# A change to a kernel

A Trainium2 kernel in Tile for eight cores. Each change is traced through the code before it is run; then its result is given, and at the end why.

## The inputs

From the reference program:

~~~python
kernel_name = 'mk_audio_tower_d1_tok_audfeat768_r4_b19ad9'
~~~

The reference program's inputs, by name, type and shape, before any split over the cores:

~~~text
x: bfloat16 [32, 125, 192]
L0_tok_w: bfloat16 [192, 1]
L0_tok_b: bfloat16 [1]
L0_attn_w_qkv: bfloat16 [576, 192]
L0_attn_b_qkv: bfloat16 [576]
L0_attn_w_proj: bfloat16 [192, 192]
L0_attn_b_proj: bfloat16 [192]
L0_attn_sw_qkv: bfloat16 [576]
L0_attn_sw_proj: bfloat16 [192]
L0_attn_s_a1: bfloat16 [1]
L0_attn_s_attn: bfloat16 [1]
L0_attn_s_a2: bfloat16 [1]
L0_attn_s_a3: bfloat16 [1]
L0_ffn_scale: bfloat16 [192]
L0_ffn_gate_w: bfloat16 [16, 192]
L0_ffn_gate_b: bfloat16 [16]
L0_ffn_w1: bfloat16 [16, 192, 384]
L0_ffn_b1: bfloat16 [16, 384]
L0_ffn_w2: bfloat16 [16, 192, 192]
L0_ffn_b2: bfloat16 [16, 192]
~~~

## The kernel

This version passes the check below.

~~~python
import contextlib
import ml_dtypes
import numpy as np
import concourse.bass as bass
from concourse import mybir
BF = mybir.dt.bfloat16
F16 = mybir.dt.float16
F32 = mybir.dt.float32
I8 = mybir.dt.int8
I16 = mybir.dt.int16
U16 = mybir.dt.uint16
I32 = mybir.dt.int32
ALU = mybir.AluOpType
ACT = mybir.ActivationFunctionType
AX = mybir.AxisListType
NB, N, C, KEEP = 4, 125, 192, 88
H, DH = 12, 16
E, TOPK, INTER = 16, 4, 192
G, GB = 2, 2
T = GB * KEEP
HW = 96
NT = -(-GB * H * KEEP // 128)
C0 = 0.35815147
QOFF = 192.0
ALPHA, LIMIT, EPS = 1.702, 7.0, 1e-5
SILU_CAP = ALPHA * LIMIT / (1.0 + float(np.exp(-ALPHA * LIMIT)))
def input_shard_spec():
    return {"x": (("core_a", "core_b", "hbm"), None, None)}
class Plan:
    SAME, CROSS, HOLD = 0.14, 0.2, 0.03
    def __init__(self):
        self.ops = []
        self.up_last = None
        self.first_up = 1 << 30
        self.started = False
    def add(self, eng, dur, deps, fn, prio, ready=0.0, after=None):
        self.ops.append((eng, dur, list(deps), fn, prio, ready, after))
        return len(self.ops) - 1
    def order(self):
        ops = self.ops
        tail = [0.0] * len(ops)
        for i in reversed(range(len(ops))):
            for d in ops[i][2]:
                tail[d] = max(tail[d], tail[i] + ops[i][1])
        free, end, todo, out = {}, {}, set(range(len(ops))), []
        while todo:
            cand = []
            for i in todo:
                eng, dur, deps, _, prio, ready, after = ops[i]
                if any(d not in end for d in deps) or (after and after[0] not in end):
                    continue
                t = max(ready, free.get(eng, 0.0))
                for d in deps:
                    t = max(t, end[d] + (self.SAME if ops[d][0] == eng else self.CROSS))
                if after:
                    t = max(t, end[after[0]] + after[1])
                cand.append((t, i))
            t0, i0 = min(cand)
            eng = ops[i0][0]
            t, i = min(
                ((t, i) for t, i in cand if ops[i][0] == eng and t <= t0 + self.HOLD),
                key=lambda c: (ops[c[1]][4], -tail[c[1]], c[1]),
            )
            end[i] = free[eng] = t + ops[i][1]
            todo.remove(i)
            out.append((t, i))
        out.sort(key=lambda c: (c[0], c[1]))
        return out, end
    def emit(self, filler, warm_from):
        out, end = self.order()
        pe = None
        for t, i in out:
            if self.ops[i][0] == "E":
                if pe is not None and t > warm_from and not self.started:
                    for _ in range(int((t - max(pe, warm_from)) * 0.5 / 0.185)):
                        filler()
                pe = end[i]
                self.started = self.started or i == self.first_up
            self.ops[i][3]()
def kernel(tc, ins, outs):
    nc = tc.nc
    out = outs[0]
    x = ins["x"]
    V, S, P, PE = nc.vector, nc.scalar, nc.gpsimd, nc.tensor
    def const(name, arr, dt):
        np_dt = {BF: ml_dtypes.bfloat16, F32: np.float32}[dt]
        return nc.inline_tensor(np.ascontiguousarray(arr).astype(np_dt), name=name)
    negt = np.where(np.arange(N)[None, :] < np.arange(N)[:, None], -1e-30, 0.0)
    headmask = np.zeros((128, 6))
    for h in range(6):
        headmask[16 * h : 16 * h + 16, h] = 1
    linone = np.zeros((2, E * INTER))
    linone[1] = 1
    f32pack = np.zeros((128, 128 + N + 6))
    f32pack[:, :128] = np.eye(128)
    f32pack[:N, 128 : 128 + N] = negt
    f32pack[:, 128 + N :] = headmask
    d_f32 = const("c_f32", f32pack, F32)
    d_iota = const("c_iota", np.broadcast_to(np.arange(KEEP), (N, KEEP)), BF)
    d_ones = const("c_ones", np.ones((1, 4 * T)), BF)
    d_onesf = const("c_onesf", np.ones((1, 4 * T)), F32)
    d_linone = const("c_linone", linone.reshape(1, -1), BF)
    with (
        tc.sbuf_pool(name="const", bufs=1) as cp,
        tc.sbuf_pool(name="work", bufs=1) as wpool,
        tc.sbuf_pool(name="moe", bufs=6) as mp,
        tc.psum_pool(name="ps0", bufs=3) as pp0,
        tc.psum_pool(name="ps1", bufs=3) as pp1,
        tc.psum_pool(name="acc", bufs=1) as ap_,
    ):
        head = contextlib.ExitStack()
        hp = head.enter_context(tc.sbuf_pool(name="head", bufs=1))
        marks = {}
        def after(a, b):
            info = mybir.DependencyInfo(mybir.DependencyClass.NoSync, mybir.DependencyReason.DATA)
            tc.add_manual_dep(a.ins, b.ins.name, info, reason="issue order")
        flip = [0]
        def ps(shape, dt=F32, name="ps", g=None):
            if g is None:
                flip[0] ^= 1
                g = flip[0]
            return (pp0, pp1)[g].tile(shape, dt, name=name, tag="ps")
        blk = contextlib.ExitStack()
        blk.enter_context(tc.block(schedule_with_timeline_sim=True))
        xs = hp.tile([N, NB, C], BF, name="xs")
        nc.sync.dma_start(xs[:], x.rearrange("b t c -> t b c"))
        wtok = hp.tile([N, C], BF, name="wtok")
        nc.scalar.dma_start(wtok[:], ins["L0_tok_w"].rearrange("c o -> o c").broadcast_to([N, C]))
        scal = cp.tile([128, 5], BF, name="scal")
        nc.scalar.dma_start(scal[:, 4:5], ins["L0_tok_b"][None, :].broadcast_to([128, 1]))
        cf = cp.tile([128, 128 + N + 6], F32, name="cf")
        nc.sync.dma_start(cf[:], d_f32[:])
        identf = cf[:, 0:128]
        negT = cf[0:N, 128 : 128 + N]
        hmask = cf[:, 128 + N :]
        pcol = hp.tile([HW, 2, 8], BF, name="pcol")
        fsc = cp.tile([HW, 2], BF, name="fsc")
        col = lambda ap: ap.rearrange("(k p) -> p k", p=HW)
        pm = lambda ap: ap.rearrange("(p k) -> p k", p=HW)
        wr = hp.tile([HW, 8, C], BF, name="wr")
        nc.sync.dma_start(wr[:, 0:6, :], ins["L0_attn_w_qkv"].rearrange("(p k) c -> p k c", p=HW))
        xnT = cp.tile([HW + 1, 2, NB * KEEP], BF, name="xnT")
        iota = hp.tile([N, KEEP], BF, name="iota")
        with nc.allow_non_contiguous_dma(reason="small parameter columns"):
            nc.scalar.dma_start(pcol[:, 0, 0:6], pm(ins["L0_attn_sw_qkv"]))
            nc.scalar.dma_start(iota[:], d_iota[:])
            nc.sync.dma_start(xnT[HW : HW + 1], d_ones[:].rearrange("o (z t) -> o z t", z=2))
            nc.scalar.dma_start(pcol[:, 0, 6:8], pm(ins["L0_attn_sw_proj"]))
            P.dma_start(scal[:, 0:1], ins["L0_attn_s_a1"][None, :].broadcast_to([128, 1]))
            P.dma_start(pcol[:, 1, 0:6], pm(ins["L0_attn_b_qkv"]))
            P.dma_start(scal[:, 2:3], ins["L0_attn_s_a2"][None, :].broadcast_to([128, 1]))
            P.dma_start(pcol[:, 1, 6:8], pm(ins["L0_attn_b_proj"]))
            P.dma_start(scal[:, 1:2], ins["L0_attn_s_attn"][None, :].broadcast_to([128, 1]))
            P.dma_start(scal[:, 3:4], ins["L0_attn_s_a3"][None, :].broadcast_to([128, 1]))
        nc.sync.dma_start(wr[:, 6:8, :], ins["L0_attn_w_proj"].rearrange("(p k) c -> p k c", p=HW))
        S.preload_act_table_set("natural_log_exp_and_others")
        Q = [cp.tile([HW, 2 * 1360], BF, name=f"Q{g}") for g in range(G)]
        VB = [cp.tile([KEEP, GB, 12 * HW], F16, name=f"VB{g}") for g in range(G)]
        ohp = hp.tile([N, NB, 3 * KEEP], BF, name="ohp")
        xlT = cp.tile([HW, 2, NB * KEEP], BF, name="xlT")
        oT = cp.tile([HW + 1, G, 2, T], BF, name="oT")
        tT = cp.tile([HW + 1, G, 2, T], BF, name="tT")
        tF = cp.tile([HW + 1, G, 2, T], F32, name="tF")
        epst = cp.tile([128, 4], F32, name="epst")
        V.memset(epst[:, 3:4], 128.0)
        V.memset(epst[:, 0:1], EPS)
        V.memset(epst[:, 1:2], 2.0**-40)
        V.memset(epst[:, 2:3], EPS * EPS)
        V.memset(ohp[:, :, 0:KEEP], 0.0)
        V.memset(ohp[:, :, 2 * KEEP :], 0.0)
        V.memset(VB[0][:], 0.0)
        for c0, c1 in ((528, 672), (1200, 1360), (1888, 2032), (2560, 2624)):
            V.memset(Q[0][:, c0:c1], 0.0)
        hz = cp.tile([128, 512], BF, name="hz")
        V.memset(hz[:], 0.0)
        acc = lambda name: ap_.tile([128, 2, 512], F32, name=name, tag="acc")
        def heat(w, src, n, behind=None):
            hot = acc("hot")
            for _ in range(n):
                i = PE.matmul(hot[:, 1, 0 : src.shape[-1]], lhsT=w, rhs=src, start=True, stop=True)
                if behind is not None:
                    after(i, behind)
        sf = cp.tile([128, 5], F32, name="sf")
        V.tensor_copy(sf[:, 4:5], scal[:, 4:5])
        sc = hp.tile([N, NB], F32, name="sc")
        tmp = hp.tile([N, NB, C], F32, name="tmp")
        for b in range(NB):
            V.tensor_tensor_reduce(
                tmp[:, b, :], xs[:, b, :], wtok[:], 1.0, sf[0:N, 4:5], ALU.mult, ALU.add, sc[:, b : b + 1]
            )
        rank = hp.tile([N, NB], F32, name="rank")
        scB_ = ps([N, NB, N], F32, "scB")
        for b in range(NB):
            PE.transpose(scB_[:, b, :], sc[:, b : b + 1].broadcast_to([N, N]), identf[0:N, 0:N])
        swf = cp.tile([HW, 8], F32, name="swf")
        rsw = cp.tile([HW, 8], F32, name="rsw")
        V.tensor_copy(swf[:], pcol[:, 0, :])
        V.reciprocal(rsw[:], swf[:])
        st = hp.tile([N, NB, 6], F32, name="st")
        mv = hp.tile([N, NB, 2], F32, name="mv")
        rstd = hp.tile([N, NB], F32, name="rstd")
        nbias = hp.tile([N, NB], F32, name="nbias")
        xnf = hp.tile([N, NB, C], F32, name="xnf")
        xh = hp.tile([N, NB, C], BF, name="xh")
        xl = hp.tile([N, NB, C], BF, name="xl")
        for b in range(NB):
            V.bn_stats(st[:, b, :], xs[:, b, :])
            V.bn_aggr(mv[:, b, :], st[:, b, :])
        S.activation(rstd[:], mv[:, :, 1], ACT.Ln, bias=epst[0:N, 0:1])
        S.activation(rstd[:], rstd[:], ACT.Exp, scale=-0.5)
        V.scalar_tensor_tensor(nbias[:], mv[:, :, 0], -1.0, rstd[:], ALU.mult, ALU.mult)
        for b in range(NB):
            P.tensor_scalar(xnf[:, b, :], xs[:, b, :], rstd[:, b : b + 1], nbias[:, b : b + 1], ALU.mult, ALU.add)
        V.tensor_copy(sf[:, 0:4], scal[:, 0:4])
        rs = cp.tile([128, 4], F32, name="rs")
        V.reciprocal(rs[:], sf[:, 0:4])
        identb = cp.tile([128, 128], BF, name="identb")
        V.tensor_copy(identb[:], identf)
        identh = cp.tile([128, 128], F16, name="identh")
        P.tensor_copy(identh[:], identf)
        for b in range(NB):
            V.scalar_tensor_tensor(
                tmp[:, b, 0:N], scB_[:, b, :], sc[:, b : b + 1], negT, ALU.subtract, ALU.is_gt, accum_out=rank[:, b : b + 1]
            )
            V.tensor_scalar(ohp[:, b, KEEP : 2 * KEEP], iota[:], rank[:, b : b + 1], None, ALU.is_equal)
        for g in range(G):
            gs = slice(g * GB, g * GB + GB)
            S.copy(xh[:, gs], xnf[:, gs])
            V.tensor_tensor(xl[:, gs], xnf[:, gs], xh[:, gs], ALU.subtract)
        w8 = hp.tile([HW, 8, C], I8, name="w8")
        wi = hp.tile([HW, 8, 2, HW + 1], BF, name="wi")
        wt = cp.tile([HW + 1, 2, 4 * C], BF, name="wt")
        bsw = cp.tile([HW, 8], F32, name="bsw")
        def quant(k0, k1):
            ks_ = slice(k0, k1)
            for j in range(k0, k1):
                S.activation(w8[:, j, :], wr[:, j, :], ACT.Copy, scale=rsw[:, j : j + 1])
                if j % 2:
                    V.tensor_copy(
                        wi[:, j - 1 : j + 1, :, 0:HW], w8[:, j - 1 : j + 1, :].rearrange("p j (z c) -> p j z c", z=2)
                    )
            V.tensor_tensor(bsw[:, ks_], pcol[:, 1, ks_], rsw[:, ks_], ALU.mult)
            if k0:
                V.tensor_scalar(bsw[:, ks_], bsw[:, ks_], rs2[0:HW], None, ALU.mult)
            V.tensor_copy(wi[:, ks_, 0, HW], bsw[:, ks_])
            V.tensor_tensor(wi[:, ks_, 1, HW], bsw[:, ks_], wi[:, ks_, 0, HW], ALU.subtract)
            n = k1 - k0
            for z in range(2):
                pw_ = ps([HW + 1, n, HW], BF, "pw")
                for j in range(n):
                    PE.transpose(pw_[:, j, :], wi[:, k0 + j, z, :], identb[0:HW, 0:HW])
                dst = wt[:, z, k0 * HW : k1 * HW].rearrange("c (p k) -> c p k", k=n)
                src = pw_[:].rearrange("c k p -> c p k")
                if z:
                    V.tensor_copy(dst, src)
                else:
                    S.copy(dst, src)
        quant(0, 6)
        heat(hz[:, 0:128], hz[:], 16)
        s1, sa, s2, s3 = (sf[:, i : i + 1] for i in range(4))
        rs1, rsa, rs2, rs3 = (rs[:, i : i + 1] for i in range(4))
        dv = cp.tile([128, 28], F32, name="dv")
        iv = cp.tile([128, 3], I32, name="iv")
        cell = lambda i: dv[:, i : i + 1]
        def ts(*a):
            P.tensor_scalar(*a, ALU.mult, ALU.mult)
        ts(cell(0), s1, s1, 0.25)
        ts(cell(0), cell(0), rsa, 1.0)
        cq = cell(0)
        ts(cell(1), rsa, 0.6931, 1.0)
        ts(cell(2), rsa, 0.96963238 / C0, 1.0)
        ts(cell(3), rsa, rsa, 1.0 / C0)
        ts(cell(20), sa, 64.0, 1.0)
        ks = cell(20)
        ts(cell(19), s1, rs2, 0.5)
        osc = cell(19)
        swq = cp.tile([HW, 4], BF, name="swq")
        with nc.allow_non_contiguous_dma(reason="small parameter columns"):
            nc.scalar.dma_start(swq[:], col(ins["L0_attn_sw_qkv"][0 : 2 * C]))
        scl = cp.tile([HW, 4], F32, name="scl")
        ts(scl[:], swq[:], rs1[0:HW], 1.0)
        i_gx = []
        hs = cp.tile([KEEP, G, 2, C], BF, name="hs")
        for g in range(G):
            gt = slice(g * T, g * T + T)
            ph_ = ps([HW, 2, T], F32, "gxh")
            pl_ = ps([HW, 2, T], F32, "gxl")
            for z in range(2):
                for i in range(GB):
                    b = g * GB + i
                    for dst, src in ((ph_, xh), (pl_, xl)):
                        i_ = PE.matmul(
                            dst[:, z, i * KEEP : i * KEEP + KEEP],
                            lhsT=src[:, b, z * HW : z * HW + HW],
                            rhs=ohp[:, b, KEEP : 2 * KEEP],
                            start=True,
                            stop=True,
                        )
            i_gx.append(i_)
            S.copy(xnT[0:HW, :, gt], ph_[:])
            V.tensor_copy(xlT[:, :, gt], pl_[:])
        def gather_h(g):
            pz = ps([KEEP, 2, C], F32, "gh")
            for z in range(2):
                for i in range(GB):
                    b = g * GB + i
                    o = KEEP * (1 - i) + z
                    PE.matmul(
                        pz[:, z, :], lhsT=ohp[:, b, o : o + 2 * KEEP - z : 2], rhs=xs[:, b, :], start=i == 0, stop=i == GB - 1
                    )
            S.copy(hs[:, g], pz[:])
        V.tensor_copy(dv[:, 21:24], dv[:, 1:4])
        V.tensor_copy(iv[:], dv[:, 1:4])
        V.tensor_copy(dv[:, 4:7], iv[:])
        V.tensor_tensor(cell(7), cell(1), cell(4), ALU.is_gt)
        V.tensor_tensor(dv[:, 8:10], dv[:, 2:4], dv[:, 5:7], ALU.is_lt)
        V.tensor_tensor(cell(10), cell(4), cell(7), ALU.add)
        V.tensor_tensor(dv[:, 11:13], dv[:, 5:7], dv[:, 8:10], ALU.subtract)
        n0_, bI, cI = cell(10), cell(11), cell(12)
        V.reciprocal(cell(13), n0_)
        ts(cell(14), cell(13), -1.0, 1.0)
        nrx0 = cell(14)
        P.tensor_scalar(cell(15), cell(13), 0.5, QOFF - 0.5, ALU.mult, ALU.add)
        qoff = cell(15)
        ts(cell(16), n0_, -30.0, 1.0)
        negL = cell(16)
        ts(cell(17), bI, 0.5, 1.0)
        ts(cell(18), cell(17), cell(17), -1.0)
        P.tensor_tensor(cell(18), cell(18), cI, ALU.add)
        ts(cell(18), cell(18), ks, ks)
        cc = cell(18)
        ts(cell(17), cell(17), ks, 1.0)
        P.tensor_scalar(cell(24), n0_, 256.0, 1.0, ALU.min, ALU.mult)
        n0I = cp.tile([128, 128], BF, name="n0I")
        P.tensor_scalar(n0I[:], identf, cell(24), 1.0, ALU.mult, ALU.mult)
        ts(cell(25), cell(24), ks, -QOFF)
        P.tensor_tensor(cell(17), cell(17), cell(25), ALU.add)
        bh = cell(17)
        rsc = hp.tile([KEEP, 2, C], BF, name="rsc")
        nc.scalar.dma_start(rsc[:, 0, :], ins["L0_attn_sw_qkv"][None, 2 * C : 3 * C].broadcast_to([KEEP, C]))
        nc.scalar.dma_start(rsc[:, 1, :], ins["L0_attn_sw_proj"][None, :].broadcast_to([KEEP, C]))
        rsf = cp.tile([KEEP, 2, C], F32, name="rsf")
        ts(rsf[:, 0, :], rsc[:, 0, :], rs1[0:KEEP], 1.0)
        ts(rsf[:, 1, :], rsc[:, 1, :], rs3[0:KEEP], s2[0:KEEP])
        for c0, c1 in ((528, 672), (1200, 1360), (1888, 2032), (2560, 2624)):
            P.memset(Q[1][:, c0:c1], 0.0)
        P.memset(VB[1][:], 0.0)
        gw = cp.tile([E, 2, HW + 1], BF, name="gw")
        fs1 = cp.tile([HW + 1, 2], F32, name="fs1")
        gwT = cp.tile([HW + 1, 2, E], F32, name="gwT")
        w1t = cp.tile([HW + 1, 2, 2, E * INTER], BF, name="w1t")
        w2 = cp.tile([128, 24, C], BF, name="w2")
        b2t = cp.tile([E, C], BF, name="b2t")
        def moe_weights():
            quant(6, 8)
            with nc.allow_non_contiguous_dma(reason="small parameter columns"):
                nc.sync.dma_start(gw[:, :, 0:HW], ins["L0_ffn_gate_w"].rearrange("e (z c) -> e z c", z=2))
                nc.sync.dma_start(gw[:, 0, HW : HW + 1], ins["L0_ffn_gate_b"][:, None])
                nc.sync.dma_start(fsc[:], col(ins["L0_ffn_scale"]))
            nc.sync.dma_start(oT[HW : HW + 1], d_ones[:].rearrange("o (g z t) -> o g z t", g=2, z=2))
            nc.sync.dma_start(tT[HW : HW + 1], d_ones[:].rearrange("o (g z t) -> o g z t", g=2, z=2))
            nc.sync.dma_start(tF[HW : HW + 1], d_onesf[:].rearrange("o (g z t) -> o g z t", g=2, z=2))
            P.memset(gw[:, 1, HW : HW + 1], 0.0)
            P.memset(fs1[:], 1.0)
            P.tensor_copy(fs1[0:HW], fsc[:])
            w1 = ins["L0_ffn_w1"].rearrange("e (z c) (s f) -> s z c e f", s=2, z=2)
            v1 = lambda ap: ap.rearrange("p (e f) -> p e f", f=INTER)
            for q in range(2):
                sl = slice(8 * q, 8 * q + 8)
                for s in range(2):
                    for z in range(2):
                        nc.sync.dma_start(v1(w1t[0:HW, z, s, :])[:, sl, :], w1[s, z, :, sl, :])
                if q == 0:
                    b1 = ins["L0_ffn_b1"].rearrange("e (s f) -> s e f", s=2)
                    nc.sync.dma_start(w1t[HW : HW + 1, 0].rearrange("p s (e f) -> p s e f", f=INTER), b1[None])
                    nc.sync.dma_start(w1t[HW : HW + 1, 1], d_linone[:].rearrange("o (s f) -> o s f", s=2))
            nc.sync.dma_start(b2t[:], ins["L0_ffn_b2"][:])
            nc.sync.dma_start(w2[:], ins["L0_ffn_w2"].rearrange("e i h -> (e i) h").rearrange("(k p) h -> p k h", p=128))
            gT = ps([HW + 1, 2, E], BF, "gT")
            for z in range(2):
                PE.transpose(gT[:, z, :], gw[:, z, :], identb[0:E, 0:E])
            V.tensor_tensor(gwT[:], gT[:], fs1[:, :, None].broadcast_to([HW + 1, 2, E]), ALU.mult)
        res = [cp.tile([KEEP, 2, C], BF, name=f"res{g}") for g in range(G)]
        fwT = [cp.tile([E, T], BF, name=f"fwT{g}") for g in range(G)]
        fwD = [nc.dram_tensor(f"fwD{g}", [E, T], BF) for g in range(G)]
        base_ = [None] * G
        warm = cp.tile([128, 1], F32, name="warm")
        D = [{} for _ in range(G)]
        def wtile(g, shape, dt, name, tag=None):
            return wpool.tile(list(shape), dt, name=f"{name}_{g}", tag=f"{tag or name}_{g}")
        def qkv(g):
            g0 = g * T
            qk = [ps([HW, 2, T], F32, "pqk", g=g) for _ in range(2)]
            for j in range(2):
                for zo in range(2):
                    c0 = j * C + zo * HW
                    mm = [(wt[:, zi, c0 : c0 + HW], xnT[:, zi, g0 : g0 + T]) for zi in range(2)]
                    mm += [(wt[0:HW, zi, c0 : c0 + HW], xlT[:, zi, g0 : g0 + T]) for zi in range(2)]
                    for k, (l, r) in enumerate(mm):
                        PE.matmul(qk[j][:, zo, :], lhsT=l, rhs=r, start=k == 0, stop=k == 3)
            q8 = wtile(g, [HW, 2, 2, T], I8, "q8")
            for j in range(2):
                for zo in range(2):
                    jz = 2 * j + zo
                    if j == 0:
                        S.activation(q8[:, j, zo, :], qk[j][:, zo, :], ACT.Copy, scale=scl[:, jz : jz + 1])
                    else:
                        V.tensor_scalar(q8[:, j, zo, :], qk[j][:, zo, :], scl[:, jz : jz + 1], None, ALU.mult)
            kT = wtile(g, [HW, 2, T], BF, "kT")
            P.tensor_copy(kT[:], q8[:, 1])
            src = q8[:, 0].rearrange("p z (b t) -> p z b t", t=KEEP)
            for h in (4, 5, 0, 1, 2, 3):
                o = KEEP * h
                dst = Q[g][:].rearrange("p (z w) -> p z w", w=1360)[:, :, 0:1344]
                dst = dst.rearrange("p z (b v) -> p z b v", v=672)[:, :, :, o : o + KEEP]
                if h < 4:
                    V.tensor_scalar(dst, src, hmask[0:HW, h : h + 1], None, ALU.mult)
                else:
                    P.tensor_scalar(dst, src, hmask[0:HW, h : h + 1], 1.0, ALU.mult, ALU.mult)
            D[g]["kT"] = kT
        def scores(g):
            kT = D[g]["kT"]
            t16 = wtile(g, [128, NT, KEEP], I16, "t16")
            contrib = [[] for _ in range(NT)]
            for i in range(GB):
                for zo in range(2):
                    ts0 = (1056 * i + 528 * zo) // 128
                    for k in range(5):
                        c0 = 1344 * zo + 640 * i + 128 * k
                        contrib[ts0 + k].append((Q[g][:, c0 : c0 + 128], kT[:, zo, KEEP * i : KEEP * i + KEEP]))
            for t0, n in ((0, 4), (4, 4), (8, 5), (13, 4)):
                pss = ps([128, 5, KEEP], F32, "pss", g=g)
                for k in range(n):
                    cl = contrib[t0 + k]
                    for ci, (l, r) in enumerate(cl):
                        PE.matmul(pss[:, k, :], lhsT=l, rhs=r, start=ci == 0, stop=ci == len(cl) - 1)
                S.activation(t16[:, t0 : t0 + n, :], pss[:, 0:n, :], ACT.Relu, bias=epst[:, 3:4], scale=cq)
            tl = lambda name, dt=BF, shape=(128, NT, KEEP), tag=None: wtile(g, shape, dt, name, tag)
            d = D[g]
            d["t16"] = t16
            d["m1"] = tl("m1", I16, (128, NT, 44))
            d["m2"] = tl("m2", I16, (128, NT, 22))
            d["mx"] = tl("mx", I16, (128, NT))
            d["mx4"] = tl("mx4", BF, (128, NT, 4))
            d["xi"] = tl("xi")
            d["q"] = tl("q")
            d["pb"] = tl("pb", I16)
            d["y2"] = tl("y2", F32)
            d["e"] = tl("e", F16)
            d["zz"] = t16.bitcast(F16) if hasattr(t16, "bitcast") else t16[:].bitcast(F16)
            d["sm"] = tl("sm", F32, (128, NT))
            d["si4"] = tl("si4", F16, (128, NT, 4))
            d["lw"] = d["y2"]
        def values(g):
            g0 = g * T
            pv = ps([KEEP, GB, C], F32, "pv", g=g)
            for i in range(GB):
                c0 = g0 + i * KEEP
                mm = [(xnT[:, zi, c0 : c0 + KEEP], wt[:, zi, 2 * C : 3 * C]) for zi in range(2)]
                mm += [(xlT[:, zi, c0 : c0 + KEEP], wt[0:HW, zi, 2 * C : 3 * C]) for zi in range(2)]
                for k, (l, r) in enumerate(mm):
                    PE.matmul(pv[:, i, :], lhsT=l, rhs=r, start=k == 0, stop=k == 3)
            v8 = wtile(g, [KEEP, GB, C], I8, "v8")
            vb = VB[g]
            def spread():
                for zo in range(2):
                    blk = vb[:, :, zo * 576 : zo * 576 + 576]
                    src = v8[:, :, zo * HW : zo * HW + HW].rearrange("p b (h d) -> p b h d", d=16)
                    dst = blk[:, :, 0:560].rearrange("p b (h w) -> p b h w", w=112)[:, :, :, 0:16]
                    P.tensor_copy(dst, src[:, :, 0:5, :])
                    P.tensor_copy(blk[:, :, 560:576], src[:, :, 5, :])
            def place(ready, prio):
                i = plan.add(
                    "V", 0.47, [], lambda: V.tensor_tensor(v8[:], pv[:], rsf[:, None, 0, :].broadcast_to([KEEP, GB, C]), ALU.mult), prio, ready
                )
                D[g]["hold"]["ptdone"] = [plan.add("P", 0.85, [i], spread, prio)]
            D[g]["hold"]["place"] = place
        v4 = lambda ap: ap.rearrange("p n (a c) -> p n a c", c=4)
        flat = lambda ap: ap.rearrange("p n m -> p (n m)")
        def softmax(g, n0, n1, t_ready, prio):
            n = n1 - n0
            d = {k: v[:, n0:n1] for k, v in D[g].items() if k not in ("kT", "hold")}
            h_ = D[g]["hold"]
            b4 = lambda m: m[:, :, None, :].broadcast_to([128, n, 22, 4])
            t, m1, m2, mx, mx4, xi, q, pb = (d[k] for k in ("t16", "m1", "m2", "mx", "mx4", "xi", "q", "pb"))
            e, m3, m4 = d["e"], m1.bitcast(F16), m2.bitcast(F16)
            w, ra, y = xi.bitcast(F16), q.bitcast(U16), e
            half = n * KEEP // 2
            hold2 = {}
            f = n / 8
            if "PT" not in h_:
                h_["PT"] = wtile(g, [KEEP, NT * 128], F16, "PT")
            PT = h_["PT"]
            def chain(dep, *steps, ready=0.0):
                for eng, dur, fn in steps:
                    dep = plan.add(eng, dur, [dep] if dep is not None else [], fn, prio, ready)
                return dep
            c = chain(
                None,
                ("V", 0.25 * f, lambda: V.tensor_tensor(m1, t[:, :, 0:44], t[:, :, 44:88], ALU.max)),
                ("V", 0.16 * f, lambda: V.tensor_tensor(m2, m1[:, :, 0:22], m1[:, :, 22:44], ALU.max)),
                ("V", 0.25 * f, lambda: V.tensor_reduce(mx, m2, AX.X, ALU.max)),
                ("V", 0.1, lambda: V.tensor_scalar(mx4, mx[:, :, None].broadcast_to([128, n, 4]), 255.0, None, ALU.min)),
                ("V", 0.43 * f, lambda: V.tensor_tensor(v4(xi), v4(t), b4(mx4), ALU.subtract)),
                ("V", 0.31 * f, lambda: V.tensor_scalar(xi, xi, negL, 0.0, ALU.max, ALU.min)),
                ("A", 0.87 * f, lambda: S.activation(q, xi, ACT.Identity, bias=qoff, scale=nrx0)),
                ready=t_ready,
            )
            def rem():
                pr = hold2["r"] = acc("pr")
                for k in range(2):
                    cs = slice(k * half, k * half + half)
                    PE.matmul(pr[:, k, 0:half], lhsT=identb[:], rhs=flat(xi)[:, cs], start=True, stop=False)
                    PE.matmul(pr[:, k, 0:half], lhsT=n0I[:], rhs=flat(q)[:, cs], start=False, stop=True)
            def square():
                S.activation(
                    flat(d["y2"]).rearrange("p (k c) -> p k c", k=2), hold2["r"][:, :, 0:half], ACT.Square, bias=bh, scale=ks
                )
            c2 = chain(
                c,
                ("E", 0.65 * f, rem),
                ("A", 0.85 * f, square),
                ("P", 0.81 * f, lambda: P.tensor_scalar(d["zz"], d["y2"], 1.0, cc, ALU.mult, ALU.add)),
            )
            c3 = plan.add("P", 0.74 * f, [c], lambda: P.tensor_scalar(pb, q, -128.0, 16256.0 + 128.0 * QOFF, ALU.mult, ALU.add), prio + 0.1)
            c = plan.add("V", 0.44 * f, [c2, c3], lambda: V.tensor_tensor(e, d["zz"], pb.bitcast(BF), ALU.mult), prio)
            c = chain(
                c,
                ("V", 0.25 * f, lambda: V.tensor_tensor(m3, e[:, :, 0:44], e[:, :, 44:88], ALU.add)),
                ("V", 0.16 * f, lambda: V.tensor_tensor(m4, m3[:, :, 0:22], m3[:, :, 22:44], ALU.add)),
                ("V", 0.25 * f, lambda: V.tensor_reduce(d["sm"], m4, AX.X, ALU.add)),
                ("V", 0.12, lambda: V.reciprocal(d["sm"], d["sm"])),
                ("V", 0.1, lambda: V.tensor_scalar(d["si4"], d["sm"][:, :, None].broadcast_to([128, n, 4]), 2.0**14, None, ALU.mult)),
                ("V", 0.44 * f, lambda: V.tensor_tensor(v4(w), v4(e), b4(d["si4"]), ALU.mult)),
                ("A", 0.76 * f, lambda: S.activation(d["lw"], w, ACT.Ln, scale=2.0**-14, bias=epst[:, 1:2])),
                ("A", 0.67 * f, lambda: S.activation(ra, d["lw"], ACT.Exp, scale=-1.0)),
            )
            cx = c
            c = chain(
                c,
                ("V", 0.25 * f, lambda: V.tensor_scalar(y, ra, 4.0 / 3.0, None, ALU.mult)),
                ("V", 0.25 * f, lambda: V.tensor_scalar(pb.bitcast(U16), y.bitcast(U16), 0x7C00, 0x7C00, ALU.bitwise_and, ALU.bitwise_xor)),
            )
            outs_ = []
            for t0 in range(0, n, 8):
                m = min(8, n - t0)
                hold = {}
                def tr(t0=t0, m=m, hold=hold):
                    pt = hold["pt"] = ps([KEEP, 8, 128], F16, "pt", g=g)
                    for k in range(m):
                        PE.transpose(pt[:, k, :], pb[:, t0 + k, :].bitcast(F16), identh[:])
                def cp_(t0=t0, m=m, hold=hold):
                    dst = PT[:, (n0 + t0) * 128 : (n0 + t0 + m) * 128].rearrange("p (n c) -> p n c", c=128)
                    (S.copy if n0 == g else V.tensor_copy)(dst, hold["pt"][:, 0:m, :])
                i = plan.add("E", 0.06 * m, [c], tr, prio)
                if n0 == g:
                    outs_.append(plan.add("A", 0.9, [i], cp_, prio))
                else:
                    outs_.append(plan.add("V", 0.6 if m == 8 else 0.13, [i], cp_, prio))
            h_.setdefault("ptdone", []).extend(outs_)
            h_.setdefault("expdone", []).append(cx)
        def mix(g, prio):
            h_ = D[g]["hold"]
            PT, vb = h_["PT"], VB[g]
            o8 = wtile(g, [HW, 2, T], I8, "o8")
            a8 = wtile(g, [KEEP, 2, C], I8, "a8")
            h1 = wtile(g, [KEEP, 2, C], F32, "h1")
            st2 = wtile(g, [KEEP, 2, 6], F32, "st2")
            mv2 = wtile(g, [KEEP, 2, 2], F32, "mv2")
            h_["h1"], h_["mv2"] = h1, mv2
            h_["sm2"] = wtile(g, [KEEP, 4, 2], F32, "sm2")
            h_["tn"] = wtile(g, [KEEP, 2, C], F32, "tn")
            def av():
                po = h_["po"] = ps([HW, 2, T], F32, "po", g=g)
                for i in range(GB):
                    for h in range(12):
                        r0 = i * 1056 + h * 88
                        PE.matmul(
                            po[:, h // 6, KEEP * i : KEEP * i + KEEP],
                            lhsT=vb[:, i, h * HW : h * HW + HW],
                            rhs=PT[:, r0 : r0 + 88],
                            start=h % 6 == 0,
                            stop=h % 6 == 5,
                        )
            def proj():
                pj = h_["pj"] = ps([KEEP, 2, C], F32, "pj", g=g)
                for z in range(2):
                    for zi in range(2):
                        PE.matmul(
                            pj[:, z, :], lhsT=oT[:, g, zi, z::2], rhs=wt[:, zi, 3 * C : 4 * C], start=zi == 0, stop=zi == 1
                        )
            A = lambda eng, dur, deps, fn: plan.add(eng, dur, deps, fn, prio)
            i = A("E", 1.17, h_["ptdone"], av)
            i = A("A", 0.44, [i], lambda: S.activation(o8[:], h_["po"][:], ACT.Copy, scale=osc[0:HW]))
            i = A("V", 0.25, [i], lambda: V.tensor_copy(oT[0:HW, g], o8[:]))
            i = A("E", 0.38, [i], proj)
            i = A("V", 0.47, [i], lambda: V.tensor_tensor(a8[:], h_["pj"][:], rsf[:, None, 1, :].broadcast_to([KEEP, 2, C]), ALU.mult))
            i = A("V", 0.53, [i], lambda: V.scalar_tensor_tensor(h1[:], a8[:], s3[0:KEEP], hs[:, g], ALU.mult, ALU.add))
            j = []
            for k in range(2):
                b_ = A("V", 0.27, [i], lambda k=k: V.bn_stats(st2[:, k, :], h1[:, k, :]))
                j.append(A("V", 0.08, [b_], lambda k=k: V.bn_aggr(mv2[:, k, :], st2[:, k, :])))
            h_["stat"] = j
        def rstd_act(g, prio):
            h_ = D[g]["hold"]
            tsc, r1, _, _ = (h_["sm2"][:, k, :] for k in range(4))
            var = h_["mv2"][:, :, 1]
            i = plan.add("A", 0.19, h_["stat"], lambda: S.activation(tsc, var, ACT.Ln, scale=1.0 + EPS, bias=epst[0:KEEP, 2:3]), prio)
            i = plan.add("A", 0.12, [i], lambda: S.activation(tsc, tsc, ACT.Exp, scale=-0.5), prio)
            j = plan.add("A", 0.19, h_["stat"], lambda: S.activation(r1, var, ACT.Ln, bias=epst[0:KEEP, 0:1]), prio + 0.2)
            j = plan.add("A", 0.12, [j], lambda: S.activation(r1, r1, ACT.Exp, scale=-0.5), prio + 0.2)
            h_["tsc"], h_["r1"] = i, j
        def rstd_newton(g, prio):
            h_ = D[g]["hold"]
            var = h_["mv2"][:, :, 1]
            vv = wtile(g, [KEEP, 2, 2], F32, "vv")
            ri = wtile(g, [KEEP, 2, 2], I32, "ri")
            nw = wtile(g, [KEEP, 2, 2], F32, "nw")
            rr = h_["sm2"][:, 0:2, :]
            A = lambda deps, fn: plan.add("V", 0.07, deps, fn, prio)
            i0 = A(h_["stat"], lambda: V.tensor_scalar(vv[:, 0, :], var, 1.0 + EPS, EPS * EPS, ALU.mult, ALU.add))
            i = A(h_["stat"], lambda: V.tensor_scalar(vv[:, 1, :], var, EPS, None, ALU.add))
            i = A([i0, i], lambda: V.tensor_scalar(ri[:], vv[:].bitcast(I32), 1, None, ALU.logical_shift_right))
            i = A([i], lambda: V.tensor_scalar(rr.bitcast(I32), ri[:], -1.0, float(0x5F3759DF), ALU.mult, ALU.add))
            for _ in range(3):
                i = A([i], lambda: V.scalar_tensor_tensor(nw[:], rr, -0.5, rr, ALU.mult, ALU.mult))
                i = A([i], lambda: V.tensor_tensor(nw[:], nw[:], vv[:], ALU.mult))
                i = A([i], lambda: V.scalar_tensor_tensor(rr, nw[:], 1.5, rr, ALU.add, ALU.mult))
            h_["tsc"] = h_["r1"] = i
        def norm(g, prio, table=()):
            h_ = D[g]["hold"]
            tsc = h_["sm2"][:, 0, :]
            tn, h1, mv2 = h_["tn"], h_["h1"], h_["mv2"]
            n_ = [
                plan.add(
                    "V",
                    0.29,
                    [h_["tsc"]],
                    lambda i=i: V.tensor_scalar(tn[:, i, :], h1[:, i, :], mv2[:, i, 0:1], tsc[:, i : i + 1], ALU.subtract, ALU.mult),
                    prio,
                )
                for i in range(2)
            ]
            def tr():
                ptr = h_["ptr"] = ps([HW, 2, T], F32, "ptr", g=g)
                for i in range(2):
                    for z in range(2):
                        PE.transpose(ptr[:, z, KEEP * i : KEEP * i + KEEP], tn[:, i, z * HW : z * HW + HW], identf[0:KEEP, 0:KEEP])
            i = plan.add("E", 0.44, n_, tr, prio)
            h_["tT"] = []
            h_["tT"].append(
                plan.add("V", 0.31, [i], lambda: V.tensor_scalar(tT[0:HW, g, 0, :], h_["ptr"][:, 0, :], fs1[0:HW, 0:1], None, ALU.mult), prio)
            )
            h_["tT"].append(
                plan.add(
                    "A", 0.29, [i, *table], lambda: S.activation(tT[0:HW, g, 1, :], h_["ptr"][:, 1, :], ACT.Copy, scale=fs1[0:HW, 1:2]), prio
                )
            )
            h_["tF"] = plan.add("V", 0.43, [i], lambda: V.tensor_copy(tF[0:HW, g], h_["ptr"][:]), prio + 0.1)
        def base(g, prio):
            h_ = D[g]["hold"]
            _, r1, o1, mr = (h_["sm2"][:, k, :] for k in range(4))
            bs = base_[g] = wtile(g, [KEEP, 2, C], F32, "base")
            i = plan.add("P", 0.15, [h_["r1"]], lambda: P.tensor_scalar(o1, r1, 1.0, 1.0, ALU.add, ALU.mult), prio)
            j = plan.add("P", 0.15, [h_["r1"]], lambda: P.tensor_tensor(mr, h_["mv2"][:, :, 0], r1, ALU.mult), prio)
            h_["base"] = [
                plan.add(
                    "P",
                    0.5,
                    [i, j],
                    lambda k=k: P.tensor_scalar(
                        bs[:, k, :], h_["h1"][:, k, :], o1[:, k : k + 1], mr[:, k : k + 1], ALU.mult, ALU.subtract
                    ),
                    prio,
                )
                for k in range(2)
            ]
        def gating(g, prio):
            h_ = D[g]["hold"]
            def logits():
                pg = h_["pg"] = acc("pg")[0:KEEP, 0, 0 : 2 * E].rearrange("p (z e) -> p z e", z=2)
                for i in range(2):
                    for z in range(2):
                        PE.matmul(
                            pg[:, i, :], lhsT=tF[:, g, z, KEEP * i : KEEP * i + KEEP], rhs=gwT[:, z, :], start=z == 0, stop=z == 1
                        )
            w_ = lambda name, shape=(KEEP, 2, E), dt=F32: wtile(g, shape, dt, name)
            gsb, m8, ge, gm, th, gs_, fw = (
                w_("gsb"), w_("m8", (KEEP, 2, 8)), w_("ge"), w_("gm"), w_("th"), w_("gs_", (KEEP, 2)), w_("fw", dt=BF)
            )
            bc = lambda ap: ap.broadcast_to([KEEP, 2, E])
            A = lambda eng, dur, deps, fn: plan.add(eng, dur, deps, fn, prio)
            i = A("E", 0.65, [h_["tF"]], logits)
            i = A("V", 0.1, [i], lambda: V.tensor_copy(gsb[:], h_["pg"]))
            h_["pg_free"] = i
            m_ = [A("V", 0.08, [i], lambda k=k: V.max(m8[:, k, :], gsb[:, k, :])) for k in range(2)]
            i = A("V", 0.1, m_, lambda: V.tensor_tensor(ge[:], gsb[:], bc(m8[:, :, 0:1]), ALU.subtract))
            j = A("V", 0.1, m_, lambda: V.tensor_tensor(gm[:], gsb[:], bc(m8[:, :, 3:4]), ALU.is_ge))
            i = A("A", 0.12, [i, *h_.get("table", [])], lambda: S.activation(th[:], ge[:], ACT.Tanh, scale=0.5))
            k = A("V", 0.1, [i], lambda: V.tensor_scalar(ge[:], th[:], -1.0, 1.0, ALU.mult, ALU.add))
            j = A("V", 0.1, [i, j], lambda: V.scalar_tensor_tensor(gm[:], th[:], 1.0, gm[:], ALU.add, ALU.mult))
            k = A("V", 0.27, [k], lambda: V.reciprocal(ge[:], ge[:]))
            k = A("V", 0.1, [k, j], lambda: V.tensor_tensor(ge[:], ge[:], gm[:], ALU.mult))
            j = A("V", 0.1, [k], lambda: V.tensor_reduce(gs_[:], ge[:], AX.X, ALU.add))
            j = A("V", 0.08, [j], lambda: V.reciprocal(gs_[:], gs_[:]))
            j = A("V", 0.1, [j, k], lambda: V.tensor_tensor(fw[:], ge[:], bc(gs_[:, :, None]), ALU.mult))
            def flip_():
                pfw = h_["pfw"] = acc("pfw").bitcast(BF)[0:E, 0, 0 : 2 * KEEP].rearrange("p (b t) -> p b t", b=2)
                for i in range(2):
                    PE.transpose(pfw[:, i, :], fw[:, i, :], identb[0:KEEP, 0:KEEP])
            def spread():
                V.tensor_copy(fwT[g][:], h_["pfw"].rearrange("p b t -> p (b t)"))
                nc.sync.dma_start(fwD[g][:].rearrange("(o m) t -> m o t", o=2), fwT[g][:])
                for jj in range(6):
                    r, m0 = jj // 2, 4 * (jj % 2)
                    dst = Wt[g][:, 4 * jj : 4 * jj + 4, :]
                    for o in range(2):
                        src = fwD[g][8 * o + m0 : 8 * o + m0 + 4, :][None]
                        if r == 1:
                            nc.sync.dma_start(dst[64 * o : 64 * o + 64], src.broadcast_to([64, 4, T]))
                        elif r == 2 * o:
                            nc.sync.dma_start(dst, src.broadcast_to([128, 4, T]))
            i = A("E", 0.2, [j], flip_)
            h_["fwT"] = A("V", 0.16, [i], spread)
        col_ = lambda p: 3 * (p % 8) + p // 8
        up_ev = {0: [], 1: []}
        def up(g, jj, prio):
            h_ = D[g]["hold"]
            sl, lh = SL[g][:, 4 * jj : 4 * jj + 4, :], {}
            acts = []
            for k2 in range(2):
                for lin in range(2):
                    hold = {}
                    def mm(k2=k2, lin=lin, hold=hold):
                        dst = hold["p"] = ps([128, 2, T], F32, ("pgl", "pln")[lin], g=k2)
                        for k in range(2):
                            j = col_(4 * jj + 2 * k2 + k)
                            for z in range(2):
                                PE.matmul(
                                    dst[:, k, :],
                                    lhsT=w1t[:, z, lin, 128 * j : 128 * j + 128],
                                    rhs=tT[:, g, z, :],
                                    start=z == 0,
                                    stop=z == 1,
                                )
                    def ev_(k2=k2, lin=lin, hold=hold):
                        l = lh.get("l")
                        if l is None:
                            l = lh["l"] = mp.tile([128, 4, T], BF, name="l")
                        if lin:
                            S.copy(l[:, 2 * k2 : 2 * k2 + 2, :], hold["p"][:])
                        else:
                            S.activation(sl[:, 2 * k2 : 2 * k2 + 2, :], hold["p"][:], ACT.Silu, scale=ALPHA)
                    old = up_ev[k2]
                    dep = [*h_["tT"], *old[-3:-2]]
                    if plan.up_last is not None:
                        dep.append(plan.up_last)
                    i = plan.up_last = plan.add("E", 0.36, dep, mm, prio)
                    plan.first_up = min(plan.first_up, i)
                    i = plan.add("A", 0.34, [i], ev_, prio)
                    old.append(i)
                    acts.append(i)
            i = plan.add("V", 0.25, acts, lambda: V.tensor_scalar(lh["l"][:], lh["l"][:], LIMIT + 1.0, 1.0 - LIMIT, ALU.min, ALU.max), prio)
            j = plan.add("V", 0.25, acts, lambda: V.tensor_scalar(sl, sl, SILU_CAP, 1.0 / ALPHA, ALU.min, ALU.mult), prio)
            h_[jj] = plan.add("V", 0.44, [i, j], lambda: V.tensor_tensor(sl, sl, lh["l"][:], ALU.mult), prio)
        yb = {}
        def down(g, jj, prio, w_lat, deps):
            h_ = D[g]["hold"]
            hh = SL[g][:, 4 * jj : 4 * jj + 4, :]
            i = plan.add(
                "V", 0.44, [h_[jj]], lambda: V.tensor_tensor(hh, hh, Wt[g][:, 4 * jj : 4 * jj + 4, :], ALU.mult), prio, after=(h_["fwT"], w_lat)
            )
            def mm():
                if jj == 0:
                    y_ = acc("y")
                    yb[g] = [y_[0:KEEP, i, 0:C] for i in range(2)]
                    for i in range(2):
                        PE.matmul(yb[g][i], lhsT=fwT[g][:, KEEP * i : KEEP * i + KEEP], rhs=b2t[:], start=True, stop=False)
                for k in range(4):
                    p = 4 * jj + k
                    for i in range(2):
                        PE.matmul(
                            yb[g][i], lhsT=SL[g][:, p, KEEP * i : KEEP * i + KEEP], rhs=w2[:, col_(p), :], start=False, stop=p == 23
                        )
            i = plan.add("E", 0.8, [i, *deps], mm, prio)
            if jj == 5:
                for k in range(2):
                    i = plan.add(
                        "V", 0.27, [i, *h_["base"]], lambda k=k: V.tensor_tensor(res[g][:, k, :], base_[g][:, k, :], yb[g][k], ALU.add), prio
                    )
            return i
        def exchange(g):
            with tc.collective(replica_groups=[list(range(8))], shared_outs=[ev[g][:]], sems=1) as ccx:
                (recv,) = ccx.sems
                ccx.remote_dma_broadcast_einops(
                    ev[g][:],
                    res[g][:].rearrange("p b c -> p (b c)"),
                    remote_sem=recv,
                    repeat="R p f -> S p R f",
                )
                ccx.wait_inc(recv, 16, acquire=[ev[g][:]])
        def store(g):
            ov = out.rearrange("(r g b) t c -> g r (b t) c", g=G, b=GB)[g].rearrange("r (q z) c -> q r (z c)", z=2)
            for r0, eng in ((0, nc.sync), (4, nc.scalar)):
                eng.dma_start(ov[:, r0 : r0 + 4], ev[g][:, r0 : r0 + 4])
        for g in range(G):
            D[g]["hold"] = {}
            heat(hz[:, 0:128], hz[:, 0:440], 3, i_gx[g])
            qkv(g)
            scores(g)
            values(g)
            gather_h(g)
        moe_weights()
        head.close()
        with tc.sbuf_pool(name="late", bufs=1, reuse_waits="tile") as lp:
            Wt = [lp.tile([128, 24, T], BF, name=f"Wt{g}") for g in range(G)]
            SL = [lp.tile([128, 24, T], BF, name=f"SL{g}") for g in range(G)]
            ev = [lp.tile([KEEP, 8, 2 * C], BF, name=f"ev{g}") for g in range(G)]
            plan = Plan()
            D[0]["hold"]["place"](28.3, 0.9)
            D[1]["hold"]["place"](31.1, 1.4)
            softmax(0, 0, 8, 27.6, 0)
            softmax(0, 8, NT, 28.5, 0.2)
            mix(0, 0.3)
            rstd_act(0, 0.3)
            softmax(1, 0, 8, 30.5, 1)
            softmax(1, 8, NT, 31.4, 1.2)
            h0, h1_ = D[0]["hold"], D[1]["hold"]
            table = plan.add(
                "A",
                1.4,
                [h0["r1"], h0["tsc"], *h1_["expdone"]],
                lambda: S.activation(warm[0:KEEP], epst[0:KEEP, 0:1], ACT.Silu),
                0.5,
            )
            h0["table"] = h1_["table"] = [table]
            norm(0, 0.6, [table])
            gating(0, 2)
            mix(1, 1.5)
            rstd_newton(1, 1.6)
            norm(1, 1.7, [table])
            gating(1, 1.8)
            base(0, 5)
            base(1, 5)
            for g in range(G):
                for jj in range(6):
                    up(g, jj, 3 + g)
            last = [h1_["fwT"], h0["fwT"], h1_["pg_free"]]
            for g in range(G):
                for jj in range(6):
                    last = [down(g, jj, 6 + g, (3.7, 4.2, 4.9, 5.6, 6.2, 6.7)[jj], last)]
            e0 = flat(D[0]["e"][:])
            with tc.manual_schedule(
                engines={mybir.EngineType.PE, mybir.EngineType.DVE, mybir.EngineType.Activation, mybir.EngineType.Pool}
            ):
                plan.emit(lambda: heat(identh[:], e0[:, 0:440], 1), 38.0)
            blk.close()
            for g in range(G):
                exchange(g)
            for g in range(G):
                store(g)
~~~

## The check

Each version is built for the chip and then run in the instruction-level simulator with its race detector on. The run must end, and the outputs must be finite and agree with the reference within bounds. A version can fail by a data race, a semaphore race, a deadlock, NaN or inf, wrong values, a read of memory that it has not written, or a refusal by the build. The simulator fills memory that was never written with NaN and refuses most reads of bytes that still belong to an earlier tile. Tile gives a tile its slot at its first write; tiles of one tag take their slots in the order in which the code first writes them, while other ready work may be reordered; a deadlock over slots is found when the kernel is built.

## Change 1, to the kernel above

~~~diff
--- before.py
+++ after.py
@@ -330,11 +330,7 @@
         ts(cell(18), cell(18), ks, ks)
         cc = cell(18)
         ts(cell(17), cell(17), ks, 1.0)
-        P.tensor_scalar(cell(24), n0_, 256.0, 1.0, ALU.min, ALU.mult)
         n0I = cp.tile([128, 128], BF, name="n0I")
-        P.tensor_scalar(n0I[:], identf, cell(24), 1.0, ALU.mult, ALU.mult)
-        ts(cell(25), cell(24), ks, -QOFF)
-        P.tensor_tensor(cell(17), cell(17), cell(25), ALU.add)
         bh = cell(17)
         rsc = hp.tile([KEEP, 2, C], BF, name="rsc")
         nc.scalar.dma_start(rsc[:, 0, :], ins["L0_attn_sw_qkv"][None, 2 * C : 3 * C].broadcast_to([KEEP, C]))
@@ -810,6 +806,10 @@
             scores(g)
             values(g)
             gather_h(g)
+        P.tensor_scalar(cell(24), n0_, 256.0, 1.0, ALU.min, ALU.mult)
+        P.tensor_scalar(n0I[:], identf, cell(24), 1.0, ALU.mult, ALU.mult)
+        ts(cell(25), cell(24), ks, -QOFF)
+        P.tensor_tensor(cell(17), cell(17), cell(25), ALU.add)
         moe_weights()
         head.close()
         with tc.sbuf_pool(name="late", bufs=1, reuse_waits="tile") as lp:
@@ -853,7 +853,7 @@
             with tc.manual_schedule(
                 engines={mybir.EngineType.PE, mybir.EngineType.DVE, mybir.EngineType.Activation, mybir.EngineType.Pool}
             ):
-                plan.emit(lambda: heat(identh[:], e0[:, 0:440], 1), 38.0)
+                plan.emit(lambda: heat(identh[:], e0[:, 0:440], 1), 28.0)
             blk.close()
             for g in range(G):
                 exchange(g)
~~~

### Trace

1. The diff, hunk by hunk.
 - Hunk 1 takes four Pool instructions out of the setup: `cell(24)` (clamped n0), `n0I`, `cell(25)`, and the add into `cell(17)`. The `n0I` tile and `bh = cell(17)` stay.
 - Hunk 2 puts the same four after the `qkv/scores/values/gather_h` loop and before `moe_weights()`.
 - Hunk 3 changes `warm_from` from 38.0 to 28.0. It concerns the filler `heat(identh[:], e0[:, 0:440], 1)`, which reads `e_0` and writes the PSUM tag `acc`.

2. Does anything read the moved cells too early? `n0I` is read only in `rem()`, and `bh` only in `square()`. Both closures run inside `plan.emit`, after hunk 2. Between the old and new places, `scores` reads `cq` = cell(0), and `qkv` reads `scl` and `hmask`. None reads cells 17, 24, 25.

3. Are the inputs of the moved lines intact? `n0_` is cell(10), and no later line rewrites it. `cell(17)` was scaled by `ks` beforehand, and `cell(18)` took its value before that scaling. The arithmetic is unchanged. All operands are SBUF, so Pool may touch them. The cross-engine reads of `n0I` and `bh` are tracked by tile dependencies, so the move closes.

4. When does `emit` now produce fillers? It needs `pe is not None`, `t > warm_from` and `not self.started`. The first E operation only sets `pe`. From the second on, every gap of at least 0.37 gives a filler. The question is whether one comes before the first write of `e_0`.

5. Who writes `e_0`? `d["e"] = tl("e", F16)` in `scores(0)` only makes the tile. Its first write is `V.tensor_tensor(e, d["zz"], pb.bitcast(BF), ALU.mult)` in `softmax(0, 0, 8, ...)`, columns 0 to 703, inside the plan. The filler reads columns 0 to 439 of it.

6. Run `order()` for V, first chunk (f = 1).
 - m1 27.60-27.85, m2 27.99-28.15, mx 28.29-28.54.
 - Chunk two's m1 28.54-28.82; mx4 28.82-28.92.
 - `place` for g0 28.92-29.39; subtract 29.39-29.82.
 - Chunk two's m2 to 30.00; negL step 30.00-30.31.
 - `q` on A 30.51-31.38. `rem` on E 31.58-32.23, so `pe` = 32.23.

7. Run the second chunk (n = 9, f = 1.125).
 - mx 30.31-30.59; g1's m1 to 30.84; mx4 to 30.94; g1's m2 to 31.14.
 - Subtract 31.14-31.63; g1's mx to 31.88; negL step 31.88-32.22.
 - Its `q` can start on A at 32.425. The first chunk's `square` can start at 32.431, inside HOLD = 0.03, and has priority 0 against 0.2. So `square` is 32.43-33.28, and `q` is 33.28-34.26.
 - The second `rem` comes at 34.46.

8. When is the write of `e_0`? `zz` on Pool starts no earlier than 33.48, takes 0.81, and ends at 34.29 or later. With CROSS 0.2 the V multiply stands at 34.49 or later. The margin to 34.46 is only 0.03, so it needs a check. From the end of `square`, `rem` is 0.979 + 0.2 = 1.179 later and `e` is 0.2 + 0.81 + 0.2 = 1.21 later. Pool or V contention only moves `e` further back. No other A operation is ready at 33.28 with better priority than 0.2, since g1's `q` has priority 1. Had `q` gone before `square`, `rem` would be earlier still.

9. Fillers before the second `rem`: `t` = 34.46, above 28.0, and `started` is false. The count is int((34.46 - 32.23) * 0.5 / 0.185) = 6. Those six matmuls are traced before the multiply that first writes `e_0`. With 38.0 the same test is false at 34.46, and no filler appeared until after 38, when `e_0` held data.

10. Could some earlier write cover `e_0`? It has its own tag `e_0` in `wpool`, bufs=1, and `y = e` and the `e` slices are written only by plan steps. Tile's own data dependency for this read needs an earlier-traced writer, and there is none. `manual_schedule` covers PE and DVE, so the emitted order is kept on each of these engines, and the multiply, traced later, waits for these reads. The read therefore finds bytes never written, NaN in the simulator.

11. Does the `hot` output matter? It is never read, and the next `rem` starts with `start=True`, so NaN there would not reach an output. `hot` also takes the single `acc` slot, but `square` is emitted at 32.43, before these fillers, so the slot can turn over. The fault is at the read of the moving operand itself.

12. Weighing: the Pool move is harmless. The lowered threshold places six PE reads of `e_0` ahead of its first write on every run of the plan. The forecast is a refused read of unwritten memory.

Verdict before the run: it reads memory that it has not written, or goes out of bounds (chance of passing: 4 in 100).

### Result

The version read memory that it had not written, or went out of bounds.

~~~text
concourse.bass_interp.WorkerFailure: Worker process crashed during simulation: 1 (exit code 1), 2 (exit code 1), 3 (exit code 1), 4 (exit code 1), 5 (exit code 1), 6 (exit code 1), 7 (exit code 1), 8 (exit code 1)
Worker 1 raised RuntimeError: Attempt to read data for sbuf tensor e_0_422 (id: 76) accessed memory that's uninitialized
(The other workers' errors are in this exception's `raised`, and on stderr.)
~~~

## Trying a fix

Steps 9 and 10 found it: the tensor `e_0_422` (id 76) of Worker 1's message is the tile `e_0`, read by fillers admitted at 28.0. The repair can supply an operand written long before; `hz` is one, which keeps both the threshold and the Pool move.

~~~diff
--- before.py
+++ after.py
@@ -850,9 +850,8 @@
                 for jj in range(6):
                     last = [down(g, jj, 6 + g, (3.7, 4.2, 4.9, 5.6, 6.2, 6.7)[jj], last)]
-            e0 = flat(D[0]["e"][:])
             with tc.manual_schedule(
                 engines={mybir.EngineType.PE, mybir.EngineType.DVE, mybir.EngineType.Activation, mybir.EngineType.Pool}
             ):
-                plan.emit(lambda: heat(identh[:], e0[:, 0:440], 1), 28.0)
+                plan.emit(lambda: heat(hz[:, 0:128], hz[:, 0:440], 1), 28.0)
             blk.close()
             for g in range(G):
~~~

`hz` lies in the const pool and is cleared by `V.memset` in the setup, so every filler reads written bytes, and earlier `heat` calls already use these operands. The fillers keep their number and their `acc` tiles, a slot order that the failing version built without deadlock. `hot` is never read. The remaining risk is a later fault that the crash hid, such as an ordering around the early fillers; it weighs little. Chance of passing: 92 in 100.

The patched version passed the check.

The run confirms that the patched version builds and passes; it was not run on a chip. It cures the fault, since the fillers now read only bytes written in the setup. The 28.0 threshold and the Pool move stay. The fillers give up the softmax data of `e_0` and stream zeros. The run prints no schedule, so the number of fillers is unproven, and no run tested the Pool move alone.

## Why change 1 failed

A matmul's read of SBUF bytes that nothing has written is refused; the message shows it here. Tile's own data dependency for this read needs an earlier-traced writer, so none could hold the filler back. Before the change, the threshold of 38.0 kept fillers out of those gaps.

On a chip the matmul would read stale SBUF, but nothing reads `hot`, and the later `rem` opens its group with `start=True`, so only the checker objects.

The trace in hindsight. The forecast was right. Steps 4, 5 and 9 decided it: the filler condition, the first writer of `e_0`, and a count of six from int((34.46 - 32.23) * 0.5 / 0.185), which recounts to 6.03. Steps 2, 3 and 12, which cleared the Pool move, are supported by the patched version, which keeps it.

Steps 6 to 8 agree with a recount from the durations printed in the code: the second `rem` stands at 34.46 and the multiply at 34.49, so the margin is only 0.03. These times are a hand run of the model, which no run prints. The message settles that a read came before the write; it does not give the gap or the count.

To carry over. When the start time of filler work is moved earlier in a planned schedule, check that every operand the filler reads has its first write traced before the earliest place a filler can now land.
